# A change to a kernel

A Trainium2 kernel in raw Bass. Each change is traced through the code before it is run; then its result is given, and at the end why.

## The inputs

From the reference program:

~~~python
kernel_name = 'mk_seq_postln_d2_jaxref_r8_9ad444'
~~~

The reference program's inputs, by name, type and shape:

~~~text
L0_attn_hidden_states: float32 [1, 1024, 512]
L0_attn_w_in: float32 [1284, 512]
L0_attn_conv_w: float32 [768, 4]
L0_attn_conv_b: float32 [768]
L0_attn_A_log: float32 [4]
L0_attn_D: float32 [4]
L0_attn_dt_bias: float32 [4]
L0_attn_w_out: float32 [512, 512]
L0_attn_ln1_w: float32 [512]
L0_attn_ln2_w: float32 [512]
L0_attn_gate_w: float32 [1792, 512]
L0_attn_up_w: float32 [1792, 512]
L0_attn_down_w: float32 [512, 1792]
L0_ffn_W_gate: float32 [1376, 512]
L0_ffn_W_up: float32 [1376, 512]
L0_ffn_W_down: float32 [512, 1376]
L1_attn_weight_qkv: float32 [6144, 512]
L1_attn_weight_proj: float32 [512, 4096]
L1_ffn_gate_w: float32 [512, 8]
L1_ffn_up_w: float32 [512, 1024]
L1_ffn_down_w: float32 [1024, 512]
L1_ffn_fc1_w: float32 [512, 256]
L1_ffn_fc2_w: float32 [256, 512]
L1_ffn_expert_w: float32 [256, 256]
L1_ffn_ln_gamma: float32 [512]
L1_ffn_ln_beta: float32 [512]
~~~

## The kernel

This version passes the check below. Parts that the changes do not touch are left out, as marked.

~~~python
import concourse.bass as bass
from concourse import mybir
P = 128
T = 1024
D = 512
NT = T // P
KD = D // P
HALF = 512
NH = 4
NCONV = 6
TAPS = 4
NKV = 8
EPS = 1e-5
F32 = mybir.dt.float32
F32R = mybir.dt.float32r
# ... lines 16 to 22 stand in the diff
        self.layer, self.first, self.tiles, self.final = layer, first, tiles, final
        self.attention = attention
        self.pairs = [min(2, tiles - 2 * p) for p in range((tiles + 1) // 2)]
        self.mats = 1 if layer == "E" else 2
def plan():
    blocks = [Block("M", 0, 6, False), Block("M", 6, 4, False), Block("M", 10, 4, True),
              Block("F", 0, 6, False), Block("F", 6, 5, True),
              Block("A", 0, 0, True, attention=True),
              Block("E", 0, 4, False), Block("E", 4, 4, True)]
# ... lines 32 to 34 left out
        b.group0, b.down0, b.use0, b.norm0 = groups, downs, list(uses), norms
# ... lines 36 to 44 left out
        b.group1 = b.group0 + 2 * b.tiles
        b.next_up = next((n for n in blocks[i + 1:] if not n.attention), None)
        b.fresh = i == 0 or blocks[i - 1].final
    return blocks
def build_program(nc, t):
    blocks = plan()
    here = [16512]
    def place(name, shape, dtype=F32, at=None):
        size = 4
        for n in shape:
            size *= n
        if at is None:
            at = here[0]
            here[0] = at + (size + 31) // 32 * 32
        return nc.alloc_sbuf_tensor_at(name, [P, *shape], dtype, offset=at), at + (size + 31) // 32 * 32
    xres, _ = place("xres", [NT, D])
# ... lines 61 to 67 left out
    raw = [place(f"raw{s}", [2 * KD * P])[0] for s in range(3)]
    xn = [place(f"xn{u}", [D])[0] for u in range(2)]
    rb = [place(f"rb{u}", [D])[0] for u in range(2)]
    ln1, _ = place("ln1", [D])
    ln2, _ = place("ln2", [D])
    gamma, _ = place("gamma", [D])
    beta, _ = place("beta", [D])
    ident, _ = place("ident", [P])
    tri, _ = place("tri", [P])
    after, _ = place("after", [P])
    ones, _ = place("ones", [P])
    conv_w, _ = place("conv_w", [NCONV, TAPS])
    conv_b, _ = place("conv_b", [NCONV])
    heads_in, _ = place("heads_in", [3, NH])
    dtw, _ = place("dtw", [KD, NH])
    dtw_hi, _ = place("dtw_hi", [KD, NH], F32R)
    dtw_lo, _ = place("dtw_lo", [KD, NH], F32R)
    gw, _ = place("gw", [KD, 8])
    gw_hi, _ = place("gw_hi", [KD, 8], F32R)
    gw_lo, _ = place("gw_lo", [KD, 8], F32R)
    neg_A, _ = place("neg_A", [NH])
    dts = [place(f"dts{i}", [NT, NH])[0] for i in range(6)]
    dt_sp, _ = place("dt_sp", [NT, NH])
    decay, _ = place("decay", [NT, NH])
    to_end, _ = place("to_end", [NT, NH])
    stat = [place(f"stat{i}", [6])[0] for i in range(1)][0]
    mv, _ = place("mv", [2])
    ve, _ = place("ve", [1])
    ry, _ = place("ry", [1])
    rt, _ = place("rt", [1])
# ... lines 98 to 102 left out
    z, e_z = place("z", [NH, T], at=e)
    lat_exp, e2 = place("lat_exp", [2, 2 * P], at=e)
    lat_fc2, e2 = place("lat_fc2", [2, D], at=e2)
    lat_fc1, e2 = place("lat_fc1", [2, D], at=e2)
    lat_e2, e2 = place("lat_e2", [2, D], at=e2)
    assert e2 <= e_z
    acc = [None, None]
    acc[0], e = place("acc0", [T], at=e_z)
    acc[1], e = place("acc1", [T], at=e)
    wv, e = place("wv", [NKV, D], at=e)
    wps, e = place("wps", [NKV, D], at=e)
# ... lines 114 to 131 stand in the diff
    wd_lo, e = place("wd_lo", [MAXT, D], F32R, at=e)
    st_hi, st_lo = [None, None], [None, None]
    for u in range(2):
        st_hi[u], e = place(f"st_hi{u}", [2 * KD, P], F32R, at=e)
        st_lo[u], e = place(f"st_lo{u}", [2 * KD, P], F32R, at=e)
    mix_hi, e = place("mix_hi", [KD, D], F32R, at=e)
    mix_lo, e = place("mix_lo", [KD, D], F32R, at=e)
# ... lines 139 to 143 left out
    bank = [nc.alloc_psum_tensor(f"bank{i}", [P, 512], F32) for i in range(8)]
# ... lines 145 to 155 left out
    S = {n: nc.alloc_semaphore(n) for n in names}
    def wait(e, name, value):
        if isinstance(value, int) and value <= 0:
            return
        e.wait_ge(S[name], value)
    def tok(i):
        return bass.ds(i * P, P)
    def heads(ap):
# ... lines 164 to 167 left out
    with block:
        @block.sync
        def _(sp):
            def raw_load(slot, use, dst, src):
                wait(sp, f"w_lo{slot}", use)
                sp.dma_start(dst, src).then_inc(S[f"raw_in{slot}"], 16)
            def load_win(piece):
                raw_load(piece % 2, piece // 2, raw[piece % 2][:, :], t["w_in"][piece])
            def load_x(i):
# ... lines 177 to 204 stand in the diff
                raw_load(s, use, raw[s][:, 0:w],
                         t["up_" + b.layer][bass.ds(b.first + 2 * p + s, 1)].rearrange("o p n -> p (o n)"))
            def load_down(b, p, n):
                raw_load(2, b.use0[2] + p, raw[2][:, 0:n * D].rearrange("p (k n) -> p k n", k=n),
                         t["down_" + b.layer][bass.ds(b.first + 2 * p, n)].rearrange("k p n -> p k n"))
            def pair(b, p, n, following):
                load_down(b, p, n)
                if following is not None:
# ... lines 213 to 220 stand in the diff
                full = sum(n == 2 for n in b.pairs[1:])
                if full:
                    with sp.Fori(0, full) as p:
                        pair(b, p, 2, (b, p + 1, 2))
                for p in range(full, len(b.pairs)):
                    if p + 1 < len(b.pairs):
                        pair(b, p, b.pairs[p], (b, p + 1, b.pairs[p + 1]))
                    elif b.next_up is not None:
                        pair(b, p, b.pairs[p], (b.next_up, 0, 2))
                    else:
                        pair(b, p, b.pairs[p], None)
            def store(p, u):
                wait(sp, "out_done", 2 * p + u + 1)
# ... lines 234 to 238 left out
            for u in range(2):
                sp.wait_ge(S[f"out_sent{u}"], 16 * NT // 2)
        @block.gpsimd
        def _(pool):
# ... lines 243 to 251 left out
            def lo(slot, use, src, hi, dst):
                wait(pool, f"w_hi{slot}", use + 1)
                pool.tensor_tensor(dst, src, hi.bitcast(F32), ALU.subtract).then_inc(S[f"w_lo{slot}"], 1)
            def lo_win(piece):
                s = piece % 2
                lo(s, piece // 2, raw[s][:, :].rearrange("p (a k n) -> p a k n", a=2, k=KD),
                   up_hi[s][:, :, :, :], up_lo[s][:, :, :, :])
            def lo_up(b, p, s):
                w = b.mats * KD * P
                lo(s, b.use0[s] + p, raw[s][:, 0:w].rearrange("p (a k n) -> p a k n", a=b.mats, k=KD),
                   up_hi[s][:, 0:b.mats, :, :], up_lo[s][:, 0:b.mats, :, :])
            def lo_down(b, p, n):
                at = bass.ds(2 * p, n)
                lo(2, b.use0[2] + p, raw[2][:, 0:n * D].rearrange("p (k n) -> p k n", k=n),
                   wd_hi[:, at, :], wd_lo[:, at, :])
# ... lines 267 to 269 left out
            def sum_wp(i):
                g, half = i // 2, i % 2
                pool.wait_ge(S[f"wp_in{i % 2}"], 16 * (i // 2 + 1))
                for r in range(2):
                    if half == 0 and r == 0:
                        continue
                    if half == 0:
                        ins = pool.tensor_tensor(wps[:, g, :], wpraw[0][:, 0, :], wpraw[0][:, 1, :], ALU.add)
                    else:
# ... lines 279 to 281 left out
                        ins = pool.tensor_tensor(wps[:, g, :], wps[:, g, :], wpraw[1][:, r, :], ALU.add)
                    if half == 1 and r == 0:
                        ins.then_inc(S["pool_step"], 1)
                    else:
                        adds[0] += 1
# ... lines 287 to 301 stand in the diff
                wait(pool, "g_mm", c)
                pool.tensor_copy(stXB[:, :, :], xBC[:, 0:2, bass.ds(c * P + TAPS - 1, P)]
                                 ).then_inc(S["st_xb"], 1)
                wait(pool, "e_mm", c)
                a = decay[:, bass.ds(c, 1), :].rearrange("p o h -> p (o h)")
                pool.tensor_tensor(atri[:, :, :], heads(tri[:, :]), per_head(a), ALU.mult
                                   ).then_inc(S["atri_done"], 1)
                wait(pool, "edm_done", c)
                dt = dt_sp[:, bass.ds(c, 1), :].rearrange("p o h -> p (o h)")
                pool.tensor_tensor(dtri[:, :, :], heads(tri[:, :]), per_head(dt), ALU.mult
                                   ).then_inc(S["dtri_done"], 1)
            def scale(c):
# ... lines 314 to 316 left out
                pool.tensor_tensor(eD[:, :, :], eD[:, :, :], dtri[:, :, :], ALU.mult).then_inc(S["edm_done"], 1)
                wait(pool, "expe_done", c + 1)
                wait(pool, "y_mm", c)
                pool.tensor_tensor(Cs[:, :, :], xBC[:, 2:6, at], eE[:, :, :], ALU.mult).then_inc(S["cs_done"], 1)
# ... lines 321 to 324 left out
            def add_x(c):
                wait(pool, "ht_done", c + 1)
                at = bass.ds(c, 1)
                pool.tensor_tensor(xres[:, at, :], xres[:, at, :], rb[0][:, :].unsqueeze(1), ALU.add
                                   ).then_inc(S["xres_done"], 1)
            pool.wait_ge(S["a_done"], 1)
# ... lines 331 to 335 left out
                scale(s)
                prepare(s + 1)
                add_x(s - 1)
# ... lines 339 to 350 stand in the diff
                ins = None
                if b.attention or (b.layer == "E" and b.final):
                    ins = pool.tensor_copy(st_lo[u][:, 0:KD, :], xT_lo[:, :, tok(tile)].bitcast(F32))
                    k = KD
                if not b.attention:
# ... lines 356 to 365 stand in the diff
                pool.tensor_tensor(rb[u][:, :].unsqueeze(1), rb[u][:, :].unsqueeze(1),
                                   shared[:, bass.ds(tile, 1), :], ALU.add).then_inc(S["both_done"], 1)
            def split_mix(src):
# ... lines 369 to 374 stand in the diff
                    if full:
                        with pool.Fori(0, full) as p:
                            pair(b, p, 2, (b, p + 1, 2))
                    for p in range(full, len(b.pairs)):
# ... lines 379 to 404 stand in the diff
        def _(act):
            def copy(dst, src, name):
                return act.activation(dst, src, ACT.Copy).then_inc(S[name], 1)
            def hi(slot, use, src, dst):
                wait(act, f"raw_in{slot}", 16 * (use + 1))
                copy(dst, src, f"w_hi{slot}")
            def hi_win(piece):
                s = piece % 2
                hi(s, piece // 2, raw[s][:, :].rearrange("p (a k n) -> p a k n", a=2, k=KD),
                   up_hi[s][:, :, :, :])
            def hi_up(b, p, s):
                w = b.mats * KD * P
                hi(s, b.use0[s] + p, raw[s][:, 0:w].rearrange("p (a k n) -> p a k n", a=b.mats, k=KD),
                   up_hi[s][:, 0:b.mats, :, :])
            def hi_down(b, p, n):
                hi(2, b.use0[2] + p, raw[2][:, 0:n * D].rearrange("p (k n) -> p k n", k=n),
                   wd_hi[:, bass.ds(2 * p, n), :])
# ... lines 422 to 433 stand in the diff
            def evac_p1(g):
                piece, half, f = g // 4, g // 2 % 2, g % 2
                i = 2 * piece + f
                wait(act, "p1_mm", g + 1)
                if i < NCONV:
                    copy(xBC[:, i, TAPS - 1 + half * HALF:TAPS - 1 + (half + 1) * HALF], bank[g % 4][:, :], "p1_done")
# ... lines 440 to 469 left out
            act.wait_ge(S["small_in"], 16 * 5)
# ... lines 471 to 477 left out
                    conv_silu(2 * piece - 2)
                    conv_silu(2 * piece - 1)
            act.preload_act_table(ACT.Exp)
# ... lines 481 to 496 stand in the diff
                copy(XBt[:, :, :], bank[6][:, 0:2 * P].rearrange("p (a n) -> p a n", a=2), "xbt_done")
                wait(act, "d_mm", c + 1)
                wait(act, "att_done", c)
                act.activation(eD[:, :, :], bank[1][:, :].rearrange("p (h n) -> p h n", h=NH), ACT.Exp
# ... lines 501 to 504 left out
                act.activation(eE[:, :, :], bank[2][:, :].rearrange("p (h n) -> p h n", h=NH), ACT.Exp
# ... lines 506 to 510 left out
                copy(y_hi[:, :, :], y[:, :, :], "yhi_done")
# ... lines 512 to 515 left out
            evac_hi(2 * NT - 2, NT - 2, 7)
            def activate(b, g, par):
                wait(act, "gate_mm" if b.mats == 2 else "up_mm", g + 1)
# ... lines 519 to 544 stand in the diff
                ins = None
                if b.attention or (b.layer == "E" and b.final):
                    if b.attention:
                        wait(act, "xT_lo_done", b.norm0 - NT + tile + 1)
                    ins = act.activation(st_hi[u][:, 0:KD, :], xT_hi[:, :, tok(tile)].bitcast(F32), ACT.Copy)
                    k = KD
# ... lines 551 to 556 stand in the diff
                if b.fresh:
                    pending = (b.norm0 - 1, NT - 1, 7)
                if not b.attention:
                    full = sum(n == 2 for n in b.pairs[1:])
                    first = 1 if b.fresh else 0
                    for p in range(first):
                        pair(b, p, b.pairs[p], (b, p + 1, b.pairs[p + 1]), pending)
                    if full > first:
                        with act.Fori(first, full) as p:
                            pair(b, p, 2, (b, p + 1, 2))
                    for p in range(max(first, full), len(b.pairs)):
# ... lines 568 to 591 stand in the diff
                        wait(act, "out_done", tile - 1)
                        act.activation(rb[u][:, :], bank[6 + u][:, :], ACT.Copy, scale=route[u][:, 0:1]
                                       ).then_inc(S["routed_done"], 1)
                step(0, 0, True, False)
                if pending is not None:
                    evac_hi(*pending)
                step(1, 1, True, keep)
                if not b.attention:
                    wait(act, "h_done", b.group1)
                with act.Fori(1, NT // 2 - 1) as p:
                    for u in range(2):
# ... lines 603 to 608 stand in the diff
            n = [0]
            def link(ins):
                n[0] += 1
                ins.then_inc(S["dve_step"], 1)
                dve.wait_ge(S["dve_step"], base[0] + n[0])
            def loop(start, stop, per, body):
                b0 = base[0] + n[0]
                with dve.Fori(start, stop) as i:
                    base[0], n[0] = b0 + (i - start) * per, 0
# ... lines 618 to 655 stand in the diff
                rstd(xres[:, j, :], True)
                wait(dve, "tr_mm", j - 1)
                dve.scalar_tensor_tensor(out=xn[j % 2][:, :], in0=xres[:, j, :], scalar=ry[:, 0:1],
                                         in1=ln1[:, :], op0=ALU.mult, op1=ALU.mult).then_inc(S["xn_done"], 1)
# ... lines 660 to 665 stand in the diff
                if i == 0:
                    dve.wait_ge(S["pads"], 1)
                wait(dve, "conv_silu", i - 1)
                a = acc[i % 2]
                link(dve.tensor_scalar(a[:, :], xBC[:, i, TAPS - 1:], conv_w[:, i, TAPS - 1:TAPS], None, ALU.mult))
                for k in range(TAPS - 2, -1, -1):
                    ins = dve.scalar_tensor_tensor(out=a[:, :], in0=xBC[:, i, k:k + T], scalar=conv_w[:, i, k:k + 1],
                                                   in1=a[:, :], op0=ALU.mult, op1=ALU.add)
                    if k:
                        link(ins)
# ... lines 676 to 682 left out
            dve.scalar_tensor_tensor(out=av[:, :, :], in0=v[:, :, :], scalar=-1.0, in1=v[:, :, :],
                                     op0=ALU.mult, op1=ALU.max).then_inc(S["dt_v"], 1)
# ... lines 685 to 688 left out
            link(dve.tensor_tensor(s2[:, :, :], s_[:, :, :], s_[:, :, :], ALU.mult))
            link(dve.tensor_scalar(pw[:, :, :], s2[:, :, :], 1.0 / 15, None, ALU.mult))
            for m in (13, 11, 9, 7, 5, 3):
                link(dve.scalar_tensor_tensor(out=pw[:, :, :], in0=pw[:, :, :], scalar=1.0 / m, in1=s2[:, :, :],
                                              op0=ALU.add, op1=ALU.mult))
            link(dve.scalar_tensor_tensor(out=pw[:, :, :], in0=pw[:, :, :], scalar=1.0, in1=s_[:, :, :],
                                          op0=ALU.add, op1=ALU.mult))
            link(dve.tensor_scalar(v[:, :, :], v[:, :, :], 0.0, None, ALU.max))
            link(dve.scalar_tensor_tensor(out=dt_sp[:, :, :], in0=pw[:, :, :], scalar=2.0, in1=v[:, :, :],
                                          op0=ALU.mult, op1=ALU.add))
# ... lines 699 to 704 stand in the diff
                wait(dve, "o_mm", c + 1)
                wait(dve, "xres_done", c)
                dve_in = xres[:, bass.ds(c, 1), :].rearrange("p o n -> p (o n)")
                dve.tensor_tensor(rb[0][:, :], bank[5][:, :], dve_in, ALU.add).then_inc(S["ht_done"], 1)
                wait(dve, "ht_done", c + 1)
                rstd(rb[0][:, :], True)
                wait(dve, "tr_mm", j)
                dve.scalar_tensor_tensor(out=xn[0][:, :], in0=rb[0][:, :], scalar=ry[:, 0:1],
                                         in1=ln2[:, :], op0=ALU.mult, op1=ALU.mult).then_inc(S["xn_done"], 1)
            def ssd_step(c, first, normed, transposed):
# ... lines 715 to 717 left out
                dve.tensor_tensor(Xs[:, :, :], heads(XBt[:, 0, :]), per_head(w), ALU.mult).then_inc(S["xs_done"], 1)
# ... lines 719 to 721 left out
                dve.tensor_tensor(att[:, :, :], bank[0][:, :].rearrange("p (h n) -> p h n", h=NH), eD[:, :, :],
                                  ALU.mult).then_inc(S["att_done"], 1)
# ... lines 724 to 729 left out
                dve.tensor_tensor(y[:, :, :], bank[3][:, :].rearrange("p (h n) -> p h n", h=NH), xsD[:, :, :],
                                  ALU.add).then_inc(S["y1_done"], 1)
                wait(dve, "y1_done", c + 1)
                dve.tensor_tensor(y[:, :, :], y[:, :, :], z[:, :, tok(c)], ALU.mult).then_inc(S["y_done"], 1)
                wait(dve, "s_mm", c + 1)
                if first:
                    dve.tensor_copy(state[:, :, :], bank[4][:, :].rearrange("p (h n) -> p h n", h=NH)
                                    ).then_inc(S["state_done"], 1)
                else:
                    wait(dve, "expe_done", c + 1)
                    for h in range(NH):
                        ins = dve.scalar_tensor_tensor(out=state[:, h, :], in0=state[:, h, :],
                                                       scalar=eE[:, h, P - 1:P], in1=bank[4][:, h * P:(h + 1) * P],
                                                       op0=ALU.mult, op1=ALU.add)
                    ins.then_inc(S["state_done"], 1)
                wait(dve, "yhi_done", c + 1)
# ... lines 746 to 751 stand in the diff
            evac_lo(2 * NT - 2, NT - 2, 7)
            norm_h(NT - 1, 2 * NT - 1)
            def product(b, g, par, tile, half):
                wait(dve, "act_done", g + 1)
                wait(dve, "up_mm", g + 1)
                src = bank[2 * par] if b.layer == "E" else bank[2 * par + 1]
                dve.tensor_tensor(hT[:, bass.ds(tile, 1), half * HALF:(half + 1) * HALF], sg[par][:, :].unsqueeze(1),
                                  src[:, :].unsqueeze(1), ALU.mult).then_inc(S["h_done"], 1)
            def pair(b, p, n, pending=None):
                g = b.group0 + 4 * p
                product(b, g, 0, 2 * p, 0)
                if pending is not None:
                    evac_lo(*pending)
                if n == 2:
                    product(b, g + 1, 1, 2 * p + 1, 0)
                product(b, g + n, n % 2, 2 * p, 1)
                if n == 2:
                    product(b, g + n + 1, 1, 2 * p + 1, 1)
            def down_mid(b, tile, u):
                wait(dve, "down_mm", b.down0 + tile + 1)
                at = bass.ds(tile, 1)
                if b.layer == "E":
                    dve.tensor_copy(shared[:, at, :], bank[4 + u][:, :].unsqueeze(1)).then_inc(S["r_done"], 1)
# ... lines 775 to 786 stand in the diff
                                  ).then_inc(S["xn_done"], 1)
            def down_out(b, tile, u):
                wait(dve, "route_mm", tile + 1)
                alone()
                link(dve.max(top8[:, :], bank[1 + 2 * u][:, 0:8]))
                wait(dve, "routed_done", tile - 1)
                dve.tensor_tensor(route[u][:, :], top8[:, 0:1], top8[:, 1:2], ALU.add).then_inc(S["route_done"], 1)
                wait(dve, "down_mm", b.down0 + tile + 1)
                wait(dve, "both_done", tile + 1)
                dve.tensor_tensor(rb[u][:, :], bank[4 + u][:, :], rb[u][:, :], ALU.add).then_inc(S["r_done"], 1)
# ... lines 797 to 806 left out
            for i, b in enumerate(blocks):
                pending = (b.norm0 - 1, NT - 1, 7) if b.fresh else None
                if not b.attention:
# ... lines 810 to 817 left out
                    pending = None
                if b.fresh:
                    wait(dve, "xres_done", b.norm0 - NT)
                if not b.final:
                    loop(0, NT // 2, 0, lambda p: [down_mid(b, 2 * p + u, u) for u in range(2)])
                elif b.layer == "E":
                    MOE = 1 + LN_STEPS + 4 + LN_STEPS
                    down_out(b, 0, 0)
                    down_out(b, 1, 1)
                    def out_pair(p):
                        for u in range(2):
                            wait(dve, f"out_sent{u}", 16 * p)
# ... lines 830 to 844 stand in the diff
            def mm3(out, s_hi, s_lo, m_hi, m_lo, first, last):
                pe.matmul(out, s_hi, m_hi, start=first, stop=False)
                pe.matmul(out, s_hi, m_lo, start=False, stop=False)
                return pe.matmul(out, s_lo, m_hi, start=False, stop=last)
            def turn(j, src, bk, evacuated=None):
                wait(pe, "xn_done", j + 1)
                wait(pe, "xT_lo_done", j - 1 if evacuated is None else evacuated)
                for k in range(KD):
                    ins = pe.transpose(bank[bk][:, k * P:(k + 1) * P], src[:, k * P:(k + 1) * P], ident[:, :])
# ... lines 854 to 856 left out
            def p1_group(g):
                piece, half, f = g // 4, g // 2 % 2, g % 2
                s = piece % 2
                wait(pe, f"w_lo{s}", piece // 2 + 1)
# ... lines 861 to 898 left out
            pe.wait_ge(S["small_split"], 2)
            pe.wait_ge(S["lat_done"], KD)
            for c in range(NT):
                for k in range(KD):
                    ins = mm3(bank[4][:, c * NH:(c + 1) * NH], xT_hi[:, k, c * P:(c + 1) * P],
                              xT_lo[:, k, c * P:(c + 1) * P], dtw_hi[:, k, :], dtw_lo[:, k, :], k == 0, k == KD - 1)
            ins.then_inc(S["dt_mm"], 1)
            for g in range(12, 20):
                p1_group(g)
# ... lines 908 to 922 stand in the diff
                wait(pe, "st_xb", c + 1)
                wait(pe, "xbt_done", c)
                for i in range(2):
                    ins = pe.transpose(bank[6][:, i * P:(i + 1) * P], stXB[:, i, :], ident[:, :])
                ins.then_inc(S["xbt_mm"], 1)
                wait(pe, "att_done", c)
                pe.matmul(bank[0][:, :].rearrange("p (h n) -> p h n", h=NH), stXB[:, 1, :],
                          xBC[:, 2:6, bass.ds(c * P + TAPS - 1, P)], start=True, stop=True
# ... lines 931 to 934 left out
                pe.matmul(bank[1][:, :], after[:, :], flat, start=True, stop=True).then_inc(S["d_mm"], 1)
# ... lines 936 to 960 left out
            def turn_h(c):
                wait(pe, "xn_done", NT + c + 1)
# ... lines 963 to 969 left out
            pe.wait_ge(S["w_lo2"], 2)
# ... lines 971 to 979 left out
            def group(b, g, par, s, half):
                wait(pe, "h_done", g - 1)
# ... lines 982 to 988 left out
                ins.then_inc(S["up_mm"], 1)
            def pair(b, p, n, pending=None):
                g = b.group0 + 4 * p
                if pending is not None:
                    wait(pe, "xT_lo_done", b.norm0 - NT // 2)
                wait(pe, "w_lo0", b.use0[0] + p + 1)
                group(b, g, 0, 0, 0)
                if pending is not None:
                    turn(*pending)
                if n == 2:
                    wait(pe, "w_lo1", b.use0[1] + p + 1)
                    group(b, g + 1, 1, 1, 0)
                if pending is not None:
                    wait(pe, "xT_lo_done", b.norm0)
                group(b, g + n, n % 2, 0, 1)
                if n == 2:
                    group(b, g + n + 1, 1, 1, 1)
            def down(b, tile, u):
# ... lines 1007 to 1020 left out
                w_hi, w_lo = (mix_hi, mix_lo) if b.attention else (wd_hi, wd_lo)
# ... lines 1022 to 1025 left out
            for i, b in enumerate(blocks):
                pending = None
                if b.fresh:
                    pending = (b.norm0 - 1, xn[0] if i == 0 else xn[1], 7, b.norm0 - 1 if i == 0 else None)
                if not b.attention:
# ... lines 1031 to 1039 left out
                    pending = None
                    wait(pe, "w_lo2", b.use0[2] + len(b.pairs))
# ... lines 1042 to 1045 left out
                keep = b.final and b.layer != "E"
# ... lines 1047 to 1112 left out
~~~

## The check

Each version is built for the chip and then run in the instruction-level simulator with its race detector on. The run must end, and the outputs must be finite and agree with the reference within bounds. A version can fail by a data race, a semaphore race, a deadlock, NaN or inf, wrong values, a read of memory that it has not written, or a refusal by the build. The simulator fills memory that was never written with NaN and refuses most reads of bytes that still belong to an earlier tile. The race detector takes semaphore waits and drains, with what follows from them, as order. Queue order serves between TensorE's matmuls and transposes, except in the row-tile case below; on another engine it does not order a compute instruction's write after an earlier compute instruction's read, whatever the distance. It also counts as data races, when nothing orders them, two engines on one PSUM bank and 32-partition quadrant, reads included; two matmuls from different row tiles of one tiling mode into one bank and quadrant; and two Pool instructions in which different Q7 cores both read or both write the same 16 partitions, the cores being counted from each operand's start partition. A wait on an engine's compute instruction covers its earlier compute instructions. Most reads of SBUF or PSUM bytes last written under another tensor's name are refused, padding included.

## Change 1, to the kernel above

~~~diff
--- before.py
+++ after.py
@@ -16,7 +16,7 @@
 I32 = mybir.dt.int32
 ALU = mybir.AluOpType
 ACT = mybir.ActivationFunctionType
-RSQRT_GUESS = 1597463007.0
+RSQRT_GUESS = float(0x5F3759DF - (1 << 22) - (1 << 31))
 NEWTON = 3
 class Block:
     def __init__(self, layer, first, tiles, final, attention=False):
@@ -114,18 +114,20 @@
     wpraw = [None, None]
     wpraw[0], e = place("wpraw0", [2, D], at=e)
     wpraw[1], e_mix = place("wpraw1", [2, D], at=e)
-    wo_hi, e = place("wo_hi", [KD, D], F32R, at=e_z)
+    atri, e = place("atri", [NH, P], at=e_z)
+    dtri, e = place("dtri", [NH, P], at=e)
+    Xs, e = place("Xs", [NH, P], at=e)
+    stXB, e = place("stXB", [2, P], at=e)
+    XBt, e = place("XBt", [2, P], at=e)
+    wo_hi, e = place("wo_hi", [KD, D], F32R, at=e)
     wo_lo, e = place("wo_lo", [KD, D], F32R, at=e)
     ssd = {}
-    for name in ("atri", "dtri", "eD", "eE", "att", "Cs", "Xs", "xsD", "state", "y"):
+    for name in ("eD", "eE", "att", "Cs", "xsD", "state", "y"):
         ssd[name], e = place(name, [NH, P], at=e)
     y_hi, e = place("y_hi", [NH, P], F32R, at=e)
     y_lo, e = place("y_lo", [NH, P], F32R, at=e)
-    stXB, e = place("stXB", [2, P], at=e)
-    XBt, e = place("XBt", [2, P], at=e)
     end = max(e, e_mix)
-    atri, dtri, eD, eE, att = (ssd[n] for n in ("atri", "dtri", "eD", "eE", "att"))
-    Cs, Xs, xsD, state, y = (ssd[n] for n in ("Cs", "Xs", "xsD", "state", "y"))
+    eD, eE, att, Cs, xsD, state, y = (ssd[n] for n in ("eD", "eE", "att", "Cs", "xsD", "state", "y"))
     MAXT = max(b.tiles for b in blocks)
     hT, e = place("hT", [MAXT, T], at=region)
     wd_hi, e = place("wd_hi", [MAXT, D], F32R, at=e)
@@ -177,28 +179,35 @@
                 sp.dma_start(xres[:, 2 * i:2 * i + 2, :],
                              t["x"][2 * i * P:2 * (i + 1) * P, :].rearrange("(t p) d -> p t d", p=P)
                              ).then_inc(S[f"x_in{i}"], 16)
+            def load_gain(i, gain):
+                sp.dma_start(gain[:, :], t["gains"][i:i + 1, :].to_broadcast([P, D])).then_inc(S["gains_in"], 16)
             load_x(0)
+            load_gain(0, ln1)
+            load_x(1)
             load_win(0)
-            load_x(1)
-            load_win(1)
             load_x(2)
             load_x(3)
+            sp.dma_start(heads_in[:, :, :], t["heads"].unsqueeze(0).to_broadcast([P, 3, NH])
+                         ).then_inc(S["small_in"], 16)
+            for dst, name in ((conv_w, "conv_w"), (conv_b, "conv_b"), (dtw, "dtw"), (gw, "gw")):
+                sp.dma_start(dst[:], t[name]).then_inc(S["small_in"], 16)
+            load_win(1)
             sp.dma_start(lat_exp[:, :, :], t["expert"]).then_inc(S["lat_in"], 16)
             sp.dma_start(lat_fc2[:, :, :], t["fc2"]).then_inc(S["lat_in"], 16)
             sp.dma_start(lat_fc1[:, :, :], t["fc1"]).then_inc(S["lat_in"], 16)
             load_win(2)
             load_win(3)
+            for i, gain in enumerate((ln2, gamma, beta)):
+                wait(sp, "xn_done", 1)
+                load_gain(i + 1, gain)
             sp.dma_start(wv[:, :, :], t["wv"]).then_inc(S["wv_in"], 16)
             def load_wp(i):
                 wait(sp, "wp_summed", i - 1)
                 sp.dma_start(wpraw[i % 2][:, :, :], t["wp"][i]).then_inc(S[f"wp_in{i % 2}"], 16)
             for i in range(2 * NKV):
                 load_wp(i)
-                if i == 7:
+                if i == 12:
                     load_win(4)
-            for i in range(2):
-                raw_load(2, i, raw[2][:, :].rearrange("p (k n) -> p k n", k=2),
-                         t["w_out"][2 * i:2 * i + 2].rearrange("k p n -> p k n"))
             def load_up(b, p, s):
                 w = b.mats * KD * P
                 use = b.use0[s] + p
@@ -213,8 +222,13 @@
                     nb, np_, nn = following
                     for s in range(nn):
                         load_up(nb, np_, s)
+            def load_wout(i):
+                raw_load(2, i, raw[2][:, :].rearrange("p (k n) -> p k n", k=2),
+                         t["w_out"][2 * i:2 * i + 2].rearrange("k p n -> p k n"))
+            load_wout(0)
             for s in range(2):
                 load_up(blocks[0], 0, s)
+            load_wout(1)
             for b in blocks:
                 if b.attention:
                     continue
@@ -287,15 +301,11 @@
                         ins.then_inc(S["wp_summed"], 1)
             for i in range(2 * NKV):
                 sum_wp(i)
-                if i == 3:
+                if i == 9:
                     lo_win(2)
-                if i == 7:
+                if i == 12:
                     lo_win(3)
-                if i == 11:
-                    lo_win(4)
-            for i in range(2):
-                lo(2, i, raw[2][:, :].rearrange("p (k n) -> p k n", k=2),
-                   wo_hi[:, 2 * i:2 * i + 2, :], wo_lo[:, 2 * i:2 * i + 2, :])
+            lo_win(4)
             for s in range(2):
                 lo_up(blocks[0], 0, s)
             def prepare(c):
@@ -339,12 +349,6 @@
             scale(NT - 1)
             add_x(NT - 2)
             add_x(NT - 1)
-            def pair(b, p, n, following):
-                lo_down(b, p, n)
-                if following is not None:
-                    nb, np_, nn = following
-                    for s in range(nn):
-                        lo_up(nb, np_, s)
             def stage_lo(b, tile, u):
                 wait(pool, "st_hi_done", b.down0 + tile + 1)
                 k = 0
@@ -356,10 +360,6 @@
                     ins = pool.tensor_tensor(st_lo[u][:, k:k + b.tiles, :], hT[:, 0:b.tiles, tok(tile)],
                                              st_hi[u][:, k:k + b.tiles, :].bitcast(F32), ALU.subtract)
                 ins.then_inc(S["st_lo_done"], 1)
-            def keep_xn(b, tile, u):
-                wait(pool, "xn_done", b.norm0 + tile + 1)
-                pool.tensor_copy(xres[:, bass.ds(tile, 1), :], xn[u][:, :].unsqueeze(1)
-                                 ).then_inc(S["xres_done"], 1)
             def add_shared(b, tile, u):
                 wait(pool, "routed_done", tile + 1)
                 wait(pool, "r_done", b.down0)
@@ -369,6 +369,15 @@
                 wait(pool, "mixhl_hi", 1 if src is mix else 2)
                 pool.tensor_tensor(mix_lo[:, :, :], src[:, :, :], mix_hi[:, :, :].bitcast(F32),
                                    ALU.subtract).then_inc(S["mixhl_lo"], 1)
+            def pair(b, p, n, following, last_pair=False):
+                lo_down(b, p, n)
+                if last_pair:
+                    for u in range(2):
+                        stage_lo(b, u, u)
+                if following is not None:
+                    nb, np_, nn = following
+                    for s in range(nn):
+                        lo_up(nb, np_, s)
             for i, b in enumerate(blocks):
                 if not b.attention:
                     full = sum(n == 2 for n in b.pairs[1:])
@@ -379,26 +388,22 @@
                         if p + 1 < len(b.pairs):
                             pair(b, p, b.pairs[p], (b, p + 1, b.pairs[p + 1]))
                         elif b.next_up is not None:
-                            pair(b, p, b.pairs[p], (b.next_up, 0, 2))
+                            pair(b, p, b.pairs[p], (b.next_up, 0, 2), last_pair=True)
                         else:
-                            pair(b, p, b.pairs[p], None)
+                            pair(b, p, b.pairs[p], None, last_pair=True)
                     if b.layer == "F" and b.final:
                         split_mix(mix)
                     if b.layer == "E" and not b.final:
                         split_mix(lat)
-                keep = b.final and b.layer != "E"
-                for u in range(2):
-                    stage_lo(b, u, u)
+                if b.attention:
+                    for u in range(2):
+                        stage_lo(b, u, u)
                 with pool.Fori(0, NT // 2 - 1) as p:
                     for u in range(2):
                         stage_lo(b, 2 * p + u + 2, u)
-                        if keep:
-                            keep_xn(b, 2 * p + u, u)
                         if b.layer == "E" and b.final:
                             add_shared(b, 2 * p + u, u)
                 for u in range(2):
-                    if keep:
-                        keep_xn(b, NT - 2 + u, u)
                     if b.layer == "E" and b.final:
                         add_shared(b, NT - 2 + u, u)
         @block.scalar
@@ -422,12 +427,6 @@
             def evac_hi(j, tile, bk):
                 wait(act, "tr_mm", j + 1)
                 copy(xT_hi[:, :, tok(tile)], bank[bk][:, :].rearrange("p (k n) -> p k n", k=KD), "xT_hi_done")
-            for i, gain in enumerate((ln1, ln2, gamma, beta)):
-                act.dma_start(gain[:, :], t["gains"][i:i + 1, :].to_broadcast([P, D])).then_inc(S["gains_in"], 16)
-            act.dma_start(heads_in[:, :, :], t["heads"].unsqueeze(0).to_broadcast([P, 3, NH])
-                          ).then_inc(S["small_in"], 16)
-            for dst, name in ((conv_w, "conv_w"), (conv_b, "conv_b"), (dtw, "dtw"), (gw, "gw")):
-                act.dma_start(dst[:], t[name]).then_inc(S["small_in"], 16)
             act.preload_act_table(ACT.Silu)
             hi_win(0)
             hi_win(1)
@@ -481,16 +480,16 @@
             act.activation(neg_A[:, :], heads_in[:, 0, :], ACT.Exp).then_inc(S["dt_exp"], 1)
             act.wait_ge(S["dt_v"], 1)
             act.activation(dts[2][:, :, :], dts[1][:, :, :], ACT.Exp, scale=-1.0).then_inc(S["dt_exp"], 1)
+            for s in range(2):
+                hi_up(blocks[0], 0, s)
+            act.wait_ge(S["end_mm"], 1)
+            act.activation(dts[3][:, :, :], bank[4][:, 32:64].rearrange("p (c h) -> p c h", c=NT), ACT.Exp
+                           ).then_inc(S["end_exp"], 1)
             for n in range(KD):
                 wait(act, "mix_mm", n + 1)
                 copy(mix[:, n, :], bank[n][:, :], "mix_done")
             for i in range(2):
                 hi(2, i, raw[2][:, :].rearrange("p (k n) -> p k n", k=2), wo_hi[:, 2 * i:2 * i + 2, :])
-            for s in range(2):
-                hi_up(blocks[0], 0, s)
-            act.wait_ge(S["end_mm"], 1)
-            act.activation(dts[3][:, :, :], bank[4][:, 32:64].rearrange("p (c h) -> p c h", c=NT), ACT.Exp
-                           ).then_inc(S["end_exp"], 1)
             def ssd_step(c, transposed):
                 wait(act, "xbt_mm", c + 1)
                 wait(act, "s_mm", c)
@@ -519,26 +518,6 @@
                 wait(act, "h_done", g - 1)
                 act.activation(sg[par][:, :], bank[2 * par][:, :], ACT.Relu if b.layer == "E" else ACT.Silu
                                ).then_inc(S["act_done"], 1)
-            def pair(b, p, n, following, pending=None):
-                g = b.group0 + 4 * p
-                activate(b, g, 0)
-                if pending is not None:
-                    evac_hi(*pending)
-                if n == 2:
-                    activate(b, g + 1, 1)
-                hi_down(b, p, n)
-                last = g + n
-                activate(b, last, n % 2)
-                if following is not None:
-                    nb, np_, nn = following
-                    wait(act, "up_mm", last + 1)
-                    hi_up(nb, np_, 0)
-                if n == 2:
-                    activate(b, last + 1, 1)
-                if following is not None and following[2] == 2:
-                    if n == 2:
-                        wait(act, "up_mm", last + 2)
-                    hi_up(nb, np_, 1)
             def stage_hi(b, tile, u):
                 wait(act, "down_mm", b.down0 + tile - 1)
                 k = 0
@@ -551,6 +530,33 @@
                 if not b.attention:
                     ins = act.activation(st_hi[u][:, k:k + b.tiles, :], hT[:, 0:b.tiles, tok(tile)], ACT.Copy)
                 ins.then_inc(S["st_hi_done"], 1)
+            def pair(b, p, n, following, pending=None, last_pair=False):
+                g = b.group0 + 4 * p
+                activate(b, g, 0)
+                if pending is not None:
+                    evac_hi(*pending)
+                if n == 2:
+                    activate(b, g + 1, 1)
+                hi_down(b, p, n)
+                last = g + n
+                activate(b, last, n % 2)
+                if last_pair:
+                    wait(act, "h_done", b.group1 - n)
+                    for u in range(2):
+                        stage_hi(b, u, u)
+                if following is not None:
+                    nb, np_, nn = following
+                    wait(act, "up_mm", last + 1)
+                    hi_up(nb, np_, 0)
+                if n == 2:
+                    activate(b, last + 1, 1)
+                if following is not None and following[2] == 2:
+                    if n == 2:
+                        wait(act, "up_mm", last + 2)
+                    hi_up(nb, np_, 1)
+            def keep_xn(b, tile, u):
+                wait(act, "xn_done", b.norm0 + tile + 1)
+                copy(xres[:, bass.ds(tile, 1), :], xn[u][:, :].unsqueeze(1), "xres_done")
             act.preload_act_table(ACT.Silu)
             for i, b in enumerate(blocks):
                 pending = None
@@ -568,24 +574,24 @@
                         if p + 1 < len(b.pairs):
                             pair(b, p, b.pairs[p], (b, p + 1, b.pairs[p + 1]))
                         elif b.next_up is not None:
-                            pair(b, p, b.pairs[p], (b.next_up, 0, 2))
+                            pair(b, p, b.pairs[p], (b.next_up, 0, 2), last_pair=True)
                         else:
-                            pair(b, p, b.pairs[p], None)
+                            pair(b, p, b.pairs[p], None, last_pair=True)
                     pending = None
                     if b.layer == "F" and b.final:
                         copy(mix_hi[:, :, :], mix[:, :, :], "mixhl_hi")
                     if b.layer == "E" and not b.final:
                         copy(mix_hi[:, :, :], lat[:, :, :], "mixhl_hi")
                 keep = b.final and b.layer != "E"
-                if not b.attention:
-                    wait(act, "h_done", b.group1 - b.pairs[-1])
-                for u in range(2):
-                    stage_hi(b, u, u)
+                if b.attention:
+                    for u in range(2):
+                        stage_hi(b, u, u)
                 def step(tile, u, stage, evac):
                     if stage:
                         stage_hi(b, tile + 2, u)
                     if evac:
                         evac_hi(b.norm0 + tile - 1, tile - 1, 6 + (u + 1) % 2)
+                        keep_xn(b, tile - 1, (u + 1) % 2)
                     if b.layer == "E" and b.final:
                         wait(act, "route_done", tile + 1)
                         wait(act, "route_mm", tile + 1)
@@ -603,6 +609,8 @@
                         step(2 * p + u, u, True, keep)
                 for u in range(2):
                     step(NT - 2 + u, u, False, keep)
+                if keep:
+                    keep_xn(b, NT - 1, 1)
         @block.vector
         def _(dve):
             base = [0]
@@ -618,38 +626,31 @@
                     body(i)
                     assert n[0] == per, (n[0], per)
                 base[0], n[0] = b0 + (stop - start) * per, 0
-            LN_STEPS = 4 + 3 * NEWTON
-            RMS_STEPS = 5 + 3 * NEWTON
+            LN_STEPS = 4 + 2 * NEWTON
+            RMS_STEPS = 5 + 2 * NEWTON
             def alone():
                 dve.memset(spare[:, :], 0.0)
-            def rstd(src, rms):
+            def rstd(src, rms, meanwhile=alone):
                 link(dve.bn_stats(stat[:, :], src))
-                alone()
+                meanwhile()
                 link(dve.bn_aggr(mv[:, :], stat[:, :]))
                 if rms:
-                    link(dve.scalar_tensor_tensor(out=ve[:, :], in0=mv[:, 0:1], scalar=mv[:, 0:1],
+                    link(dve.scalar_tensor_tensor(out=rt[:, :], in0=mv[:, 0:1], scalar=mv[:, 0:1],
                                                   in1=mv[:, 1:2], op0=ALU.mult, op1=ALU.add))
-                    link(dve.tensor_scalar(ve[:, :], ve[:, :], EPS, None, ALU.add))
-                else:
-                    link(dve.tensor_scalar(ve[:, :], mv[:, 1:2], EPS, None, ALU.add))
+                link(dve.tensor_scalar(ve[:, :], rt[:, :] if rms else mv[:, 1:2], EPS, 0.5, ALU.add, ALU.mult))
                 link(dve.tensor_scalar(ry[:, :].bitcast(I32), ve[:, :].bitcast(I32), -0.5, RSQRT_GUESS,
                                        ALU.mult, ALU.add))
                 for _ in range(NEWTON):
                     link(dve.scalar_tensor_tensor(out=rt[:, :], in0=ry[:, :], scalar=ve[:, :], in1=ry[:, :],
                                                   op0=ALU.mult, op1=ALU.mult))
-                    link(dve.tensor_scalar(rt[:, :], rt[:, :], -0.5, 1.5, ALU.mult, ALU.add))
-                    link(dve.tensor_tensor(ry[:, :], ry[:, :], rt[:, :], ALU.mult))
+                    link(dve.scalar_tensor_tensor(out=ry[:, :], in0=rt[:, :], scalar=1.5, in1=ry[:, :],
+                                                  op0=ALU.subtract, op1=ALU.mult))
             def evac_lo(j, tile, bk):
                 wait(dve, "xT_hi_done", j + 1)
                 dve.tensor_tensor(xT_lo[:, :, tok(tile)], bank[bk][:, :].rearrange("p (k n) -> p k n", k=KD),
                                   xT_hi[:, :, tok(tile)].bitcast(F32), ALU.subtract
                                   ).then_inc(S["xT_lo_done"], 1)
-            dve.wait_ge(S["small_in"], 16 * 5)
-            for w, w_hi, w_lo in ((dtw, dtw_hi, dtw_lo), (gw, gw_hi, gw_lo)):
-                link(dve.tensor_copy(w_hi[:, :, :], w[:, :, :]))
-                dve.tensor_tensor(w_lo[:, :, :], w[:, :, :], w_hi[:, :, :].bitcast(F32), ALU.subtract
-                                  ).then_inc(S["small_split"], 1)
-            dve.wait_ge(S["gains_in"], 64)
+            dve.wait_ge(S["gains_in"], 16)
             for j in range(NT):
                 if j % 2 == 0:
                     dve.wait_ge(S[f"x_in{j // 2}"], 16)
@@ -660,6 +661,11 @@
                 if j:
                     evac_lo(j - 1, j - 1, 6 + (j - 1) % 2)
             evac_lo(NT - 1, NT - 1, 7)
+            dve.wait_ge(S["small_in"], 16 * 5)
+            for w, w_hi, w_lo in ((dtw, dtw_hi, dtw_lo), (gw, gw_hi, gw_lo)):
+                link(dve.tensor_copy(w_hi[:, :, :], w[:, :, :]))
+                dve.tensor_tensor(w_lo[:, :, :], w[:, :, :], w_hi[:, :, :].bitcast(F32), ALU.subtract
+                                  ).then_inc(S["small_split"], 1)
             for i in range(NCONV):
                 if i % 2 == 0:
                     dve.wait_ge(S["p1_done"], 2 * i + 4)
@@ -699,6 +705,10 @@
             dve.scalar_tensor_tensor(out=decay[:, :, :], in0=dt_sp[:, :, :], scalar=-1.0,
                                      in1=neg_A[:, :].unsqueeze(1).to_broadcast([P, NT, NH]),
                                      op0=ALU.mult, op1=ALU.mult).then_inc(S["a_done"], 1)
+            for i in range(2):
+                wait(dve, "w_hi2", i + 1)
+                dve.tensor_tensor(wo_lo[:, 2 * i:2 * i + 2, :], raw[2][:, :].rearrange("p (k n) -> p k n", k=2),
+                                  wo_hi[:, 2 * i:2 * i + 2, :].bitcast(F32), ALU.subtract).then_inc(S["w_lo2"], 1)
             dve.wait_ge(S["end_exp"], 1)
             link(dve.tensor_tensor(to_end[:, :, :], tail[:, :, :], dt_sp[:, :, :], ALU.mult))
             def norm_h(c, j):
@@ -746,6 +756,7 @@
                 dve.tensor_tensor(y_lo[:, :, :], y[:, :, :], y_hi[:, :, :].bitcast(F32), ALU.subtract
                                   ).then_inc(S["ylo_done"], 1)
             dve.wait_ge(S["conv_silu"], NCONV)
+            dve.wait_ge(S["gains_in"], 64)
             ssd_step(0, True, False, False)
             ssd_step(1, False, True, False)
             loop(2, NT, RMS_STEPS, lambda s: ssd_step(s, False, True, True))
@@ -775,12 +786,12 @@
                 else:
                     dve.tensor_tensor(xres[:, at, :], xres[:, at, :], bank[4 + u][:, :].unsqueeze(1), ALU.add
                                       ).then_inc(S["r_done"], 1)
-            def down_norm(b, tile, u):
+            def down_norm(b, tile, u, meanwhile=alone):
                 wait(dve, "down_mm", b.down0 + tile + 1)
                 xr = xres[:, bass.ds(tile, 1), :].rearrange("p o n -> p (o n)")
                 dve.tensor_tensor(rb[u][:, :], bank[4 + u][:, :], xr, ALU.add).then_inc(S["r_done"], 1)
                 wait(dve, "r_done", b.down0 + tile + 1)
-                rstd(rb[u][:, :], False)
+                rstd(rb[u][:, :], False, meanwhile)
                 wait(dve, "tr_mm", b.norm0 + tile - 1)
                 wait(dve, "xres_done", b.norm0 - NT + tile - 1)
                 dve.tensor_scalar(xn[u][:, :], rb[u][:, :], mv[:, 0:1], ry[:, 0:1], ALU.subtract, ALU.mult
@@ -830,15 +841,15 @@
                             down_out(b, 2 * p + u, u)
                     loop(1, NT // 2, 2 * MOE, out_pair)
                 else:
-                    down_norm(b, 0, 0)
                     if pending is not None:
-                        evac_lo(*pending)
-                    down_norm(b, 1, 1)
-                    evac_lo(b.norm0, 0, 6)
+                        down_norm(b, 0, 0, lambda: evac_lo(*pending[:3]))
+                    else:
+                        down_norm(b, 0, 0)
+                    down_norm(b, 1, 1, lambda: evac_lo(b.norm0, 0, 6))
                     def norm_pair(p):
                         for u in range(2):
-                            down_norm(b, 2 * p + u, u)
-                            evac_lo(b.norm0 + 2 * p + u - 1, 2 * p + u - 1, 6 + (u + 1) % 2)
+                            down_norm(b, 2 * p + u, u,
+                                      lambda: evac_lo(b.norm0 + 2 * p + u - 1, 2 * p + u - 1, 6 + (u + 1) % 2))
                     loop(1, NT // 2, 2 * LN_STEPS, norm_pair)
         @block.tensor
         def _(pe):
@@ -908,15 +919,16 @@
             pe.wait_ge(S["p1_done"], 20)
             pe.wait_ge(S["wv_in"], 16)
             for g in range(NKV):
+                if g == NKV // 2:
+                    pe.wait_ge(S["a_done"], 1)
+                    pe.matmul(bank[4][:, 32:64], after[:, :], decay[:, :, :].rearrange("p c h -> p (c h)"),
+                              start=True, stop=True).then_inc(S["end_mm"], 1)
                 pe.wait_ge(S["wp_summed"], 2 * (g + 1))
                 for n in range(KD):
                     ins = pe.matmul(bank[n][:, :], wv[:, g, n * P:(n + 1) * P], wps[:, g, :],
                                     start=(g == 0), stop=(g == NKV - 1))
                     if g == NKV - 1:
                         ins.then_inc(S["mix_mm"], 1)
-            pe.wait_ge(S["a_done"], 1)
-            pe.matmul(bank[4][:, 32:64], after[:, :], decay[:, :, :].rearrange("p c h -> p (c h)"),
-                      start=True, stop=True).then_inc(S["end_mm"], 1)
             pe.wait_ge(S["mix_done"], KD)
             pe.wait_ge(S["end_exp"], 1)
             def scores(c):
~~~

### Trace

1. Hunks in order.
- `RSQRT_GUESS` is lowered by 2^22 and 2^31.
- `atri, dtri, Xs, stXB, XBt` move to `e_z`; `wo_hi`/`wo_lo` and the other SSD buffers follow.
- SP takes over the gain and small loads; `load_win(1)`, `load_win(4)`, the w_out loads and the first up loads move.
- Pool: `lo_win` positions change, the w_out `lo` and `keep_xn` go, `stage_lo` for tiles 0 and 1 enters the last pair.
- ACT: loads removed, `hi_up` and the end exp go ahead of mix, `stage_hi` enters the last pair, `keep_xn` is added.
- DVE: new Newton step, `meanwhile`, small split after the first norms, w_out lo, split gains waits.
- PE: the end matmul moves to g == 4.

2. Is the Newton sign right? `ve` is h = 0.5(v+eps), whose bit pattern is 2^23 below that of v+eps. The -0.5 factor adds 2^22, which the constant removes. Subtracting 2^31 sets the sign bit, so the guess is -y. The integer is near -1.08e9, inside int32, and fp32 rounding costs about 64 units of a rough guess. Each step makes (h·y² - 1.5)·y, which flips the sign: -, +, -, +. Three steps end positive.

3. Step counts. LN links bn_stats, bn_aggr, ve, ry and 2 per Newton step: 4+2N. RMS adds `rt`: 5+2N. `evac_lo` and `alone` link nothing, so the loop assert holds. `rt`, `ve`, `ry` and `mv` are rewritten only behind a linked wait, and bn_stats's link covers the previous unlinked xn read of `ry`.

4. Layout bytes. `acc0`+`acc1` are 8192; atri, dtri and Xs (2048 each) plus stXB and XBt (1024 each) are 8192. `wo_hi` and `wo_lo` therefore cover `wv` exactly (16384), and the seven SSD buffers with `y_hi` cover `wps`. The total is the old one, reordered.

5. Does Pool's `prepare(0)` overwrite a live `acc`? Pool waits `a_done`. DVE's chain to it consumes `dt_exp` from ACT, issued after the printed `conv_silu` calls and the Exp preload. The last reads of `acc` are covered.

6. Does `wo_hi` hit a live `wv`? ACT waits `mix_mm` up to 4 before `hi(2, i...)`, and PE's last wv read is that matmul. `wo_lo` on DVE waits `w_hi2`, behind the same point. eD, Cs and state follow PE work issued after mix, so `wps` is dead too. XBt is written by ACT after `xbt_mm`.

7. `w_lo2` now has two incrementers: DVE for 1 and 2, Pool from 3. Can they mix? Pool's third needs `w_hi2` 3, which needs `raw_in2` 48, whose load waits `w_lo2` 2. They are ordered, and that load also waits for DVE's read of raw[2].

8. Start on SP: x0, ln1, x1, win0, x2, x3, five small loads, win1; none waits. DVE's `gains_in` 16 can only be ln1, because the other three wait for `xn_done` 1, which follows it. DVE then waits 64 before ssd_step, the first use of ln2. The small split comes after evac of tile 7, before PE's `small_split` 2; the first transposes need neither weight. No cycle.

9. The w_in pieces. `load_win(4)` after `load_wp(12)` needs `w_lo0` 2, given by `lo_win(2)` after `sum_wp(9)`. `load_wp(12)` needs `wp_summed` 11, reached before Pool's `lo_win(3)` at 12. `lo_win(3)` needs ACT's piece 3, which SP loaded before `wv`. `lo_win(4)` follows sum 15. ACT's middle lines are left out; the printed waits form no cycle.

10. Moved `hi_up`: SP issues load_wout(0) (no wait), load_up slot 0 after `w_lo0` 3, slot 1 after `w_lo1` 2, then load_wout(1) on `w_lo2` 1. ACT runs hi_up, end exp, mix copies, then w_out; DVE supplies `w_lo2` 1 between its two halves. Could `hi_up` overwrite `up_hi` while PE reads pieces 3 and 4? ACT's `evac_p1` waits `p1_mm` g+1 per group, and the p1 loop precedes the Exp preload. Part of that loop is left out.

11. End matmul: PE waits `a_done` at g = 4. DVE reaches `a_done` before it waits on `w_hi2`, so no cycle. It writes bank 4 while the mix groups accumulate in banks 0-3; by the PSUM page of the Trainium skill a start clears bits only in its own bank. The dt columns were consumed before `a_done`. ACT reads bank 4 after `end_mm`, and PE's `end_exp` wait stands before later use. `after`, built by Pool, precedes the `wp_summed` waits already taken.

12. Last pair, tiles = 6, p = 2, n = 2: groups g..g+3, group1 = g+4. ACT waits `h_done` g+2, so both first halves and all earlier pairs are in `hT`; tiles 0 and 1 are tokens 0-255, in half 0. With n = 1 (tiles 5) the wait is g+1, again the first half. Both need only activations ACT has issued. DVE writes the other half meanwhile, disjoint columns. `st_hi` reuse waits `down_mm` down0-1 and down0. Pool's order lo_down, stage_lo, lo_up matches ACT's hi_down, stage_hi, hi_up. The last p is always in the Python tail, so `last_pair` is reached.

13. `keep_xn` on ACT: step(1,1) keeps tile 0 from xn[0], step(2,0) tile 1 from xn[1], step(7) tile 6, then tile 7 from xn[1]. DVE's xn for tile 2 waits `xres_done` norm0-8+1, exactly keep 0, issued in step 1 and needing no tile 2 norm. xres[tile] was read before `xn_done`. Does `xres_done` from Pool and ACT race? In a fresh block DVE waits `xres_done` at norm0-NT before any down_norm, so Pool's eight precede ACT's first.

14. `evac_lo` inside `down_norm(tile)` waits `xT_hi_done` of tile-1. ACT gives it in step(tile) after `stage_hi(tile+2)`, which waits only `down_mm` down0+tile+1, already met by that DVE call. For A, pending is evacuated within down_norm(0); ACT does it after step(0). It needs the transpose of an xn written in the previous block. PE's order there is left out, but `turn` requires the pending tile before tile 0. The lambda's `u` is used at once, so binding is right.

15. Overlay with the MLP: wd_lo, st_hi and mix_hi cover moved SSD buffers, but their writes follow `up_mm` or `h_done` of block 0. PE issues those groups after its last projection, which follows the SSD reads.

16. Forecast: no fault was found. The riskiest access is ACT's `keep_xn` write with its shared `xres_done`, closed by DVE's `wait(dve, "xres_done", b.norm0 - NT)` and the xn wait. Residual risk lies in the omitted ACT and PE lines. A pass is expected.

Verdict before the run: it passes the check (chance of passing: 83 in 100).

### Result

The version passed the check.

## Why change 1 passed

A near version deadlocked:

~~~text
DeadlockException: Deadlock detected!
simulate(): machine quiescent with 22 timeline(s) still parked — deadlock:
  core 0 I-1202: parked on SemWait { wait: SyncWait { sync_type: semaphore, id: 108, ant_name: Some("raw_in0"), wait_mode: sem_ge_imm, wait_value: Some(64), wait_reg: None }, receive_overhead_ns: 8 }
  core 0 I-204: parked on SemWait { wait: SyncWait { sync_type: semaphore, id: 116, ant_name: Some("w_lo2"), wait_mode: sem_ge_imm, wait_value: Some(1), wait_reg: None }, receive_overhead_ns: 0 }
[cut]
~~~

From that version to this one:

~~~diff
--- before.py
+++ after.py
@@ -209,7 +209,4 @@
                 if i == 12:
                     load_win(4)
-            for i in range(2):
-                raw_load(2, i, raw[2][:, :].rearrange("p (k n) -> p k n", k=2),
-                         t["w_out"][2 * i:2 * i + 2].rearrange("k p n -> p k n"))
             def load_up(b, p, s):
                 w = b.mats * KD * P
@@ -226,6 +223,11 @@
                     for s in range(nn):
                         load_up(nb, np_, s)
+            def load_wout(i):
+                raw_load(2, i, raw[2][:, :].rearrange("p (k n) -> p k n", k=2),
+                         t["w_out"][2 * i:2 * i + 2].rearrange("k p n -> p k n"))
+            load_wout(0)
             for s in range(2):
                 load_up(blocks[0], 0, s)
+            load_wout(1)
             for b in blocks:
                 if b.attention:
~~~

The riskiest place is the new order on ACT. `hi_up(blocks[0], 0, s)` now stands before `hi(2, i, ...)` for w_out, so ACT waits `raw_in0` 64 before it can give `w_hi2`. DVE's new w_out loop gives `w_lo2` only after `w_hi2`, and SP's second w_out load waits `w_lo2` 1.

This version issues `load_wout(0)` (no wait), both `load_up`, then `load_wout(1)`. SP therefore blocks on `w_lo2` only after the loads ACT needs are queued; their own waits, `w_lo0` 3 and `w_lo1` 2, do not depend on w_out.

The near version issued both w_out loads before `load_up`. Its message fits: I-204, parked on `w_lo2` 1, is likely SP's second w_out load; I-1202, parked on `raw_in0` 64 = 16·(3+1), is likely ACT's first `hi_up`. SP waits for DVE, DVE for ACT, ACT for SP. Only two of the 22 parked timelines are shown.

The kernel before the change also loaded both w_out halves first, but there ACT ran `hi(2, i, ...)` before `hi_up`, and Pool supplied `w_lo2` before `lo_up`. The deciding rule comes from the code: a blocked queue issues nothing later.

On a chip. No chip run of this version is shown, and a pass in the simulator leaves that open.

The trace in hindsight. The forecast was right. Step 10 decided it: it sets down SP's new order and the matching ACT order, with the right counts, but asks only about overwriting `up_hi` and never tests the cycle that the split w_out loads avoid. Step 16 then names `keep_xn` as the riskiest access.

Step 14 is false in "which waits only `down_mm`": in block A, `stage_hi` also waits `xT_lo_done` at `b.norm0 - NT + tile + 1`. That reaches at most norm0, given by the evacuation in `down_norm(0)`, so no cycle follows.

Steps 5, 9, 10, 11, 14 and 15 rest partly on left-out lines. The pass settles, for the simulator only, the doubts about `acc` and `up_hi` reuse, the constants and PE's turn order.

To carry over. When a change reorders the consumers of staged loads on one engine, check the issuing queue's order too: a load that waits for a later consumer must not stand ahead of a load that an earlier consumer needs.
